# A change to a kernel

A Trainium2 kernel in raw Bass. Each change is traced through the code before it is run; then its result is given, and at the end why.

## The kernel

This version passes the check below. Parts that the changes do not touch are left out, as marked.

~~~python
import concourse.bass as bass
from concourse import mybir
F32 = mybir.dt.float32
F32R = mybir.dt.float32r
U8 = mybir.dt.uint8
ALU = mybir.AluOpType
ACT = mybir.ActivationFunctionType
AX = mybir.AxisListType
P = 128
EPS = 1e-5
FLT_MAX = 3.4028234663852886e38
HI, LO = 0, 1
PRODUCTS = ((HI, HI), (LO, HI), (HI, LO))
class Unit:
    def __init__(self, q, u):
        self.q, self.u = q, u
    def plus(self, d):
        return Unit(self.q + (self.u + d) // 2, (self.u + d) % 2)
    def slot(self):
        return (self.q % 2) * 2 + self.u
class Count:
    def __init__(self, nc, name, per, start=0):
        self.sem, self.per, self.start = nc.alloc_semaphore(name), per, start
    def after(self, unit, i):
        return unit.q * (2 * self.per) + (unit.u * self.per + self.start + i + 1)
    def wait(self, eng, unit, i):
        value = self.after(unit, i)
        if isinstance(value, int) and value <= self.start:
            return
        eng.wait_ge(self.sem, value)
class Tally:
    def __init__(self, nc, name, per):
        self.sem, self.per = nc.alloc_semaphore(name), per
    def wait(self, eng, block, i):
        value = block * self.per + (i + 1)
        if isinstance(value, int) and value <= 0:
            return
        eng.wait_ge(self.sem, value)
def build_block(nc, x, ctx, mask, qn_w, qn_b, cn_w, cn_b, n2_w, n2_b, q_w, kv_w, proj_w, proj_b,
                fc1_w, fc1_b, fc2_w, fc2_b, out):
    B, N, C = x.shape
    M = ctx.shape[1]
    HID = fc1_w.shape[1]
    H = 16
    D = C // H
    SCALE = D ** -0.5
    KT = C // P
    HG = P // D
    GM = HG * M
# ... lines 50 to 56 stand in the diff
    NB = B * N // TB
    JT = HID // P
    SETS = JT // 2
    assert B == 2 and N % UN == 0 and NU % 2 == 0 and NU >= 8 and NB >= 3 and SETS % 2 == 0 and NU == 16
    x_v = x.rearrange("b (n t p) c -> b p n t c", t=UT, p=P)
    mask_v = mask.rearrange("b (n t p) m -> b p n t m", t=UT, p=P)
    x2_dram = nc.dram_tensor("x2_scratch", [B * N, C], F32, kind="Internal").ap()
    x2_units = x2_dram.rearrange("(b n t p) c -> b p n t c", b=B, t=UT, p=P)
# ... lines 65 to 69 left out
    w2_scr = nc.dram_tensor("w2_scratch", [SETS, P, 4 * C], F32, kind="Internal").ap()
    base = 16512
    top = [base]
    def at(name, shape, dt, offset=None):
        size = 1 if dt is U8 else 4
        for s in shape[1:]:
            size *= s
        if offset is None:
            grain = 128 if size >= 1024 else 32
            offset = (top[0] + grain - 1) // grain * grain
            top[0] = offset + (size + 31) // 32 * 32
        return nc.alloc_sbuf_tensor_at(name, shape, dt, offset=offset)
    ident = at("ident", [P, P], F32)
# ... lines 83 to 86 left out
    region1 = top[0]
    wq = [at(f"wq{s}", [P, KT, C], F32R) for s in "hl"]
    xT = [at(f"xT{s}", [P, KT, UN], F32R) for s in "hl"]
    xhat = at("xhat", [P, UT, C], F32)
    kbd = [at(f"kbd{s}", [P, B, KT, GM], F32R) for s in "hl"]
    qT = [at(f"qT{s}", [P, KT, UN], F32R) for s in "hl"]
# ... lines 93 to 99 stand in the diff
    S1_at = top[0]
# ... lines 101 to 110 stand in the diff
    xr = at("xr", [P, 4, UT, C], F32)
    projb_at = top[0]
    projb = at("projb", [P, C], F32)
    S = [S0, S1]
# ... lines 115 to 118 left out
    assert xr_at % 128 == 0 and S0_at % 128 == 0 and PT_at % 128 == 0
    acc = [at(f"acc{t}", [P, C], F32) for t in range(BT - 3)]
    acc.append(at(f"acc{BT - 3}", [P, C], F32, offset=projb_at))
    acc += [at(f"acc{BT - 2 + i}", [P, C], F32, offset=xr_at + (2 * UT + i) * C * 4) for i in range(2)]
    fc2b = at("fc2b", [P, C], F32)
    region2 = top[0]
    kvw = at("kvw", [P, KT, 2 * C], F32)
    qraw = at("qraw", [P, KT, C], F32)
    praw = at("praw", [P, KT, C], F32)
    cx = at("cx", [P, B, C], F32)
    cxT = at("cxT", [P, KT, B, M], F32)
    rows = at("rows", [40, P], F32)
    cbn = at("cbn", [P, B, 6], F32)
    cmv = at("cmv", [P, B, 2], F32)
    cve = at("cve", [P, B], F32)
    crs = at("crs", [P, B], F32)
    end0 = top[0]
    top[0] = region2
    raw = at("raw", [P, KT, TB], F32)
    T1, T2, T4 = (at(f"T{i}", [P, 2, SB], F32) for i in (1, 2, 4))
    hring = [at(f"hring{i}", [P, C], F32) for i in range(2)]
    w1raw = at("w1raw", [P, 2, 2, 2 * P], F32)
    sums = at("sums", [P, 4, 2 * P], F32)
    ybuf_at = top[0]
# ... lines 143 to 147 left out
    end2 = top[0]
    assert end0 <= ybuf_at and end2 <= 229344, (end0, ybuf_at, end2)
    top[0] = ybuf_at
    nmax = at("nmax", [P, 2, UT, H], F32)
    esum = at("esum", [P, 2, UT, H], F32)
    rsum = at("rsum", [P, 2, UT, H], F32)
    top[0] = region1
    hop = [at(f"hop{i}", [P, 2, 2, SB], F32R) for i in range(7)]
    w2r = at("w2r", [P, 2, 2, 2, C], F32R)
    gT1_at = top[0]
    gT = [at("gT0", [P, 2, 2, TB], F32R, offset=PT_at), at("gT1", [P, 2, 2, TB], F32R)]
    assert top[0] >= S1_at
    w2raw = at("w2raw", [P, 2, C], F32)
    ybuf.append(at("ybuf3", [P, SB], F32))
    assert top[0] <= PT_at
    w1r = at("w1r", [P, 2, 7, 2, 2 * P], F32R, offset=S0_at)
    QNW, QNB, CNW, CNB, N2W, N2B, F1B = (4 * i for i in range(7))
    bank = [nc.alloc_psum_tensor(f"bank{i}", [P, 512], F32) for i in range(8)]
    bA, bS, bT, bV = bank[0:2], bank[2:4], bank[4:6], bank[6:8]
    bY, bX = bank[6:8], bank[4]
# ... lines 168 to 177 stand in the diff
    t_qbias, v_qbias, v_wscale, a_wq, v_wq, a_wp, v_wp = (sem(n) for n in ("t_qbias", "v_qbias", "v_wscale", "a_wq",
                                                                           "v_wq", "a_wp", "v_wp"))
    a_ctxT = sem("a_ctxT")
    d_qk = [sem(f"d_qw{k}") for k in range(KT)]
# ... lines 182 to 184 left out
    def count(name, per, start=0):
        return Count(nc, name, per, start)
    t_scores = count("t_scores", UT * KT)
    v_scores = count("v_scores", UT * KT, 2)
    v_max = count("v_max", UT)
    p_less = count("p_less", UT)
    a_exp = count("a_exp", UT)
# ... lines 192 to 202 stand in the diff
    a_xT = count("a_xT", UT)
    v_xT = count("v_xT", UT)
    t_q = count("t_q", UT, 1)
    a_q = count("a_q", UT)
    v_q = count("v_q", UT, 2)
    v_bn, v_mv, v_veps = count("v_bn", UT), count("v_mv", UT), count("v_veps", 1)
    p_rstd = count("p_rstd", 1)
    v_xhat = count("v_xhat", UT)
    p_projb = count("p_projb", UT)
    p_neg = count("p_neg", 1)
    counts1 = [v_scores, t_probT, a_probT, t_av, t_proj, v_res, t_q, v_q]
# ... lines 214 to 233 left out
    def f32(ap):
        return ap.bitcast(F32)
# ... lines 236 to 244 left out
    def pipeline(eng, step):
# ... lines 246 to 248 left out
        units(*LOOP, eng, lambda k: step(k, back=True, scores=True, front=True, norm=True))
        for n in range(LOOP[1], NU):
            step(static(n), back=True, scores=n + 1 < NU, front=n + 2 < NU, norm=n + 3 < NU,
                 norm2=NORM2.get(n), held=NORM2.get(n - 1), tail=n - (NU - 3) if n >= NU - 5 else None,
# ... lines 253 to 258 left out
    TILES = {1: (0, 1), 2: (2,), 3: (3, 4), 4: (5,), 5: (6, 7)}
    C_S4, C_S3, C_S2, C_S1, C_A11, C_A12, C_A22 = range(7)
    GROUPS = ((slice(C_A11, C_A22), w1raw[:, 0, :, :]), (slice(C_A22, 7), w1raw[:, 1, 1:2, :]),
              (slice(C_S1, C_A11), sums[:, C_S1:C_A11, :]), (slice(0, C_S1), sums[:, 0:C_S1, :]))
    FIRST, SECOND = slice(0, SB), slice(SB, TB)
# ... lines 264 to 267 left out
    M1, M2, M5, M6, M7, M3, M4 = range(7)
    MULS = ((C_A11, bank[0]), (C_A12, bank[1]), (C_S1, bank[2]), (C_S2, bank[3]), (C_S3, bank[5]), (C_S4, bank[0]),
            (C_A22, bank[1]))
    C11, U2, U3, U4, C12, C22, C21 = range(7)
    ADDS = ((0, M2, 1), (1, M6, 1), (2, M7, 1), (1, M5, 1), (1, M3, 1), (3, M5, 2), (2, M4, 2))
    GS = ((0, C11, 0, FIRST), (1, C12, 0, SECOND), (3, C22, 1, SECOND), (2, C21, 1, FIRST))
    def w2_in(s):
        return T1 if s == 0 else w2raw
    def w1_slot(s):
# ... lines 277 to 286 stand in the diff
        v = kbd[part][h * D:(h + 1) * D, :, 2 * h2:2 * h2 + 2, h * M:(h + 1) * M]
        return v.rearrange("p b g m -> p g b m")
    def key_psum(h2, h):
        return bank[4 + h2][h * D:(h + 1) * D, 0:2 * B * M].rearrange("p (g b m) -> p g b m", g=2, b=B)
# ... lines 291 to 293 left out
    def sync_program(sp):
# ... lines 295 to 300 left out
        sp.dma_start(cx[0:M, :, :], ctx.rearrange("b m c -> m b c")).then_inc(d_ctx, 16)
# ... lines 302 to 309 left out
        sp.dma_start(kvw[:, :, C:2 * C], kv_w[:, C:2 * C].rearrange("(k p) n -> p k n", p=P)).then_inc(d_vw, 16)
        sp.wait_ge(d_x[0], 16)
        load_x(static(2))
        sp.dma_start(praw[:, :, :], proj_w.rearrange("(k p) n -> p k n", p=P)).then_inc(d_pw, 16)
        sp.dma_start(projb[:, :], proj_b.rearrange("(a c) -> a c", a=1).to_broadcast([P, C])).then_inc(d_projb, 16)
        sp.wait_ge(d_x[1], 16)
        load_x(static(3))
# ... lines 317 to 322 stand in the diff
                         xr[:, bass.ds(k.slot(), 1), :, :]).then_inc(d_x2st, 16)
            if more:
                sp.wait_ge(d_x2st, k.q * 32 + (k.u * 16 + 16))
                load_x(k.plus(4))
                load_mask(k.plus(4))
# ... lines 328 to 331 left out
        def load_w1raw(s):
# ... lines 333 to 335 left out
            for half in range(2):
                sp.dma_start(w1raw[:, half, :, :].rearrange("p a (k n) -> p (a k) n", n=P),
                             fc1_v[s + half * SETS]).then_inc(d_w1raw, 16)
        def load_w2raw(s):
            if s == 0:
# ... lines 341 to 347 stand in the diff
                sp.dma_start(w2_in(s)[:, half, :], fc2_v[s + half * SETS]).then_inc(d_w2raw[s % 2], 16)
        def store_w1(s):
            v_w1.wait(sp, 0, 4 * s + 3)
            sp.dma_start(w1_scr[s], f32(w1r[:, w1_slot(s), :, :, :]).rearrange("p c d n -> p (c d n)")).then_inc(
# ... lines 352 to 367 left out
        def load_fc2b():
            sp.dma_start(fc2b[:, :], fc2_b.rearrange("(a c) -> a c", a=1).to_broadcast([P, C])).then_inc(d_fc2b, 16)
# ... lines 370 to 381 left out
        p_projb.wait(sp, last_unit, UT - 1)
# ... lines 383 to 390 left out
        step(last_unit, more=False)
        def block(b, before, first=False, last=False):
# ... lines 393 to 443 left out
    def gpsimd_program(pool):
        pool.memset(mhalf[:, :], -0.5).then_inc(p_half, 1)
        pool.memset(ident[:, :], 0.0).then_inc(p_ident, 1)
        pool.wait_ge(p_ident, 1)
        pool.affine_select(out=ident[:, :], in_=ident[:, :], compare_op=ALU.not_equal, fill=1.0, base=0,
                           pattern=[[-1, P]], channel_multiplier=1).then_inc(p_ident, 1)
        pool.memset(f32(kbd[LO][:, :, :, :]).rearrange("p a b c -> p (a b c)"), 0.0).then_inc(p_zkey, 1)
        pool.wait_ge(p_half, 1)
        def power(dst, src, n):
            return pool.tensor_tensor(dst, src, mhalf[0:n, 0:src.shape[1]], ALU.pow)
        def may_negate(n):
            pool.wait_ge(d_mask[n.u], n.q * 16 + 16)
            v_scores.wait(pool, n.plus(-2), UT * KT - 1)
# ... lines 457 to 459 left out
        def step(k, back=False, scores=False, front=False, norm=False, prep=None,
                 norm2=None, held=None, tail=None, bias=None):
# ... lines 462 to 464 left out
            def x_rstd():
                n = k.plus(3)
                v_veps.wait(pool, n, 0)
                v_xhat.wait(pool, n.plus(-1), UT - 1)
                power(rstd[:, :], veps[:, :], P).then_inc(p_rstd.sem, 1)
            def less_max(t):
                n = k.plus(1)
                v_max.wait(pool, n, t)
                v = S[n.u][:, t, :].rearrange("p (h m) -> p h m", h=H)
                pool.tensor_tensor(v, v, nmax[:, n.u, t, :].unsqueeze(2).to_broadcast([P, H, M]),
                                   ALU.add).then_inc(p_less.sem, 1)
            def probs(t):
                n = k.plus(1)
                v_rsum.wait(pool, n, t)
# ... lines 479 to 484 stand in the diff
                x_rstd()
# ... lines 486 to 491 stand in the diff
                return
            if prep == "scores":
                may_negate(k.plus(2))
                negative(k.plus(2))
# ... lines 496 to 502 left out
            if tail == -2:
                w1_sums(0)
            if tail == -1:
                hop_T(0, (0, 1))
            if tail == 0:
                hop_T(0, (2, 3))
            late = tail in (-2, -1, 0)
            if front:
                may_negate(k.plus(2))
            if back and not late and tail != 2:
                add_projb(k, 0)
            if front:
                negative(k.plus(2))
            if back and not late and tail != 2:
                add_projb(k, 1)
            if scores:
# ... lines 519 to 540 left out
        def w1_sums(s):
# ... lines 542 to 545 left out
            pool.tensor_tensor(sums[:, C_S3:C_S3 + 1, :], a11, a21, ALU.subtract).then_inc(p_sum.sem, 1)
            p_sum.wait(pool, 0, 4 * s)
            pool.tensor_tensor(sums[:, C_S2:C_S2 + 1, :], sums[:, C_S1:C_S1 + 1, :], a11,
                               ALU.subtract).then_inc(p_sum.sem, 1)
            p_sum.wait(pool, 0, 4 * s + 2)
            pool.tensor_tensor(sums[:, C_S4:C_S4 + 1, :], a12, sums[:, C_S2:C_S2 + 1, :],
                               ALU.subtract).then_inc(p_sum.sem, 1)
        def hop_T(b, which):
            if 0 in which:
# ... lines 555 to 557 left out
                pool.tensor_tensor(T1[:, :, :], B12, B11, ALU.subtract).then_inc(p_T.sem, 1)
            if 1 in which:
                pool.tensor_tensor(T3, B22, B12, ALU.subtract).then_inc(p_T.sem, 1)
            if 2 in which:
                p_T.wait(pool, b, 0)
                pool.tensor_tensor(T2[:, :, :], B22, T1[:, :, :], ALU.subtract).then_inc(p_T.sem, 1)
            if 3 in which:
                p_T.wait(pool, b, 2)
                pool.tensor_tensor(T4[:, :, :], B21, T2[:, :, :], ALU.subtract).then_inc(p_T.sem, 1)
        def w2_lo(s):
            a_w2.wait(pool, 0, s)
            pool.tensor_tensor(w2r[:, s % 2, :, LO, :], w2_in(s)[:, :, :], f32(w2r[:, s % 2, :, HI, :]),
                               ALU.subtract).then_inc(p_w2.sem, 1)
# ... lines 571 to 576 left out
        def block(b, before, first=False, last=False):
# ... lines 578 to 596 left out
    def scalar_program(act):
        for i in range(3, 7):
            load_row(act, i)
        act.dma_start(kvw[:, :, 0:C], kv_w[:, 0:C].rearrange("(k p) n -> p k n", p=P)).then_inc(d_kw, 16)
# ... lines 601 to 607 left out
        def q_row():
            act.wait_ge(t_qbias, 1)
            act.activation(qrow[0:1, :], bank[7][0:1, :], ACT.Copy, scale=SCALE).then_inc(a_qrow, 1)
        def wp_hi(k):
            if k == 0:
                act.wait_ge(d_pw, 16)
            act.activation(wp[HI][:, k, :], praw[:, k, :], ACT.Copy).then_inc(a_wp, 1)
        def values_out(b):
            act.wait_ge(t_vals, b + 1)
            act.activation(vtok[0:M, b, :], bank[6 + b][0:M, :], ACT.Copy).then_inc(a_vals, 1)
        act.wait_ge(p_half, 1)
        act.activation(qbias[:, :], mhalf[:, :], ACT.Copy)
        def ctxT_half():
            act.wait_ge(v_cols, 1)
            act.wait_ge(t_ctxT, 1)
            for k in range(KT):
                i = act.activation(cxT[:, k, 1, :], bank[3][:, k * M:(k + 1) * M], ACT.Identity,
                                   bias=cols[:, CNB + k:CNB + k + 1], scale=cols[:, CNW + k:CNW + k + 1])
            i.then_inc(a_ctxT, 1)
        def wq_hi(k):
            act.wait_ge(d_qk[k], 16)
            act.activation(wq[HI][:, k, :], qraw[:, k, :], ACT.Copy, scale=wscale[:, k:k + 1]).then_inc(a_wq, 1)
        def step(k, back=False, scores=False, front=False, norm=False, prep=None,
                 norm2=None, held=None, tail=None, bias=None):
            b, s, f = k, k.plus(1), k.plus(2)
            def x_hi(t):
                t_xT.wait(act, f, t)
                t_q.wait(act, f.plus(-1), UT - 1)
                act.activation(xT[HI][:, :, t * P:(t + 1) * P], bA[t][:, :].rearrange("p (k n) -> p k n", k=KT),
                               ACT.Copy).then_inc(a_xT.sem, 1)
            def q_hi(h):
                t_q.wait(act, f, h)
                for m in (2 * h, 2 * h + 1):
# ... lines 641 to 658 stand in the diff
                act.activation(v, v, ACT.Exp).then_inc(a_exp.sem, 1)
            if prep == "rows":
                return
            if prep == "q":
# ... lines 663 to 676 left out
                q_hi(0)
                q_hi(1)
                return
            if prep == "scores":
# ... lines 681 to 684 left out
                q_hi(0)
                exp_all(1)
                q_hi(1)
                values_out(1)
                return
            if front:
                x_hi(0)
                x_hi(1)
            if tail == 1:
                hop_hi(0, 0)
                hop_hi(0, 1)
# ... lines 696 to 732 stand in the diff
                w1_hi(0, 2)
                hop_hi(0, 3)
                w1_hi(0, 3)
            if tail == 2:
                hop_hi(0, 6)
# ... lines 738 to 740 left out
        def w1_hi(s, i):
            place, v = GROUPS[i]
            if i == 0:
                act.wait_ge(d_w1raw, 32 * (s + 1))
# ... lines 745 to 751 stand in the diff
            if i == 2:
                p_sum.wait(act, 0, 4 * s)
            if i == 3:
                p_sum.wait(act, 0, 4 * s + 3)
            act.activation(w1r[:, w1_slot(s), place, HI, :], v, ACT.Copy).then_inc(a_w1.sem, 1)
        def w2_hi(s):
# ... lines 758 to 761 left out
            act.activation(w2r[:, s % 2, :, HI, :], w2_in(s)[:, :, :], ACT.Copy).then_inc(a_w2.sem, 1)
        def h_raw(b, t):
# ... lines 764 to 766 left out
            bank_ = bA[0] if isinstance(b, int) and b == 0 else bX
            for k in range(KT):
                i = act.activation(raw[:, k, t * P:(t + 1) * P], bank_[:, k * P:(k + 1) * P], ACT.Identity,
                                   bias=cols[:, N2B + k:N2B + k + 1], scale=cols[:, N2W + k:N2W + k + 1])
            i.then_inc(a_raw.sem, 1)
        def hop_hi(b, i):
            if i == 0:
                a_raw.wait(act, b, BT - 1)
            if HOP_T[i] is not None:
                p_T.wait(act, b, HOP_T[i])
            if isinstance(b, int) and b == 0:
                if i == 0:
                    t_q.wait(act, last_unit, UT - 1)
                if i == 3:
                    t_scores.wait(act, last_unit, UT * KT - 1)
                if i == 6:
                    v_scores.wait(act, last_unit, UT * KT - 1)
            else:
                t_M.wait(act, b, i - 7)
            act.activation(hop[i][:, HI, :, :], HOPS[i], ACT.Copy).then_inc(a_hop.sem, 1)
        def m1_copy(b, s):
            t_M.wait(act, b, 7 * s + M1)
            v_glo.wait(act, b, 4 * (s - 1) + 1)
            act.activation(ybuf[1][:, :], bank[0][:, :], ACT.Copy).then_inc(a_cp.sem, 1)
        def gelu(b, s, i):
            n, add, half, v = GS[i]
# ... lines 793 to 799 left out
            act.activation(gT[s % 2][:, half, HI, v], y, ACT.Copy).then_inc(a_ghi.sem, 1)
        pipeline(act, step)
        def block(b, before, first=False, last=False):
            for s in range(SETS):
# ... lines 804 to 808 left out
                if first and s == 0:
                    t_proj.wait(act, last_unit, UT - 1)
# ... lines 811 to 836 left out
    def vector_program(dve):
        for c in counts1:
            dve.sem_inc(c.sem, c.start)
        dve.memset(f32(kbd[HI][:, :, :, :]).rearrange("p a b c -> p (a b c)"), 0.0).then_inc(v_zero, 1)
# ... lines 841 to 845 left out
        def ctx_variance():
# ... lines 847 to 851 left out
            dve.tensor_scalar(cve[0:M, :], cmv[0:M, :, 1], EPS, None, ALU.add).then_inc(v_cve, 1)
        def ctx_normed():
            dve.wait_ge(p_crs, 1)
# ... lines 855 to 863 left out
        def ctxT_half():
            dve.wait_ge(t_ctxT, 1)
            for k in range(KT):
                i = dve.tensor_scalar(cxT[:, k, 0, :], bank[2][:, k * M:(k + 1) * M],
                                      cols[:, CNW + k:CNW + k + 1], cols[:, CNB + k:CNB + k + 1], ALU.mult, ALU.add)
            i.then_inc(v_ctxT, 1)
        def wq_lo(k):
            dve.wait_ge(a_wq, k + 1)
            dve.scalar_tensor_tensor(out=wq[LO][:, k, :], in0=qraw[:, k, :], scalar=wscale[:, k:k + 1],
                                     in1=f32(wq[HI][:, k, :]), op0=ALU.mult, op1=ALU.subtract).then_inc(v_wq, 1)
# ... lines 874 to 876 left out
        def keys_lo(h2):
# ... lines 878 to 880 left out
            for h in range(HG):
                i = dve.tensor_tensor(key_block(LO, h2, h), key_psum(h2, h), f32(key_block(HI, h2, h)), ALU.subtract)
            i.then_inc(v_keys, 1)
        def proj_weights(tiles):
            for k in tiles:
                dve.wait_ge(a_wp, k + 1)
                dve.tensor_tensor(wp[LO][:, k, :], praw[:, k, :], f32(wp[HI][:, k, :]), ALU.subtract).then_inc(v_wp, 1)
        def step(k, back=False, scores=False, front=False, norm=False, prep=None,
                 norm2=None, held=None, tail=None, bias=None):
            b, s, f, n = k, k.plus(1), k.plus(2), k.plus(3)
            def masked(t, g_):
# ... lines 892 to 898 stand in the diff
                                  negm[:, s.u, t, :].unsqueeze(1).to_broadcast([P, HG, M]),
                                  ALU.add).then_inc(v_scores.sem, 1)
            def maximum(t):
                v_scores.wait(dve, s, (t + 1) * KT - 1)
                dve.tensor_reduce(nmax[:, s.u, t, :], S[s.u][:, t, :].rearrange("p (h m) -> p h m", h=H), AX.X,
                                  ALU.max, negate=True).then_inc(v_max.sem, 1)
            def x_lo(t):
                a_xT.wait(dve, f, t)
                v = slice(t * P, (t + 1) * P)
                dve.tensor_tensor(xT[LO][:, :, v], bA[t][:, :].rearrange("p (k n) -> p k n", k=KT),
                                  f32(xT[HI][:, :, v]), ALU.subtract).then_inc(v_xT.sem, 1)
            def q_lo(h):
                a_q.wait(dve, f, h)
                for m in (2 * h, 2 * h + 1):
                    i = dve.scalar_tensor_tensor(out=qT[LO][:, m, :], in0=bA[h][:, (m % 2) * UN:(m % 2 + 1) * UN],
# ... lines 914 to 923 stand in the diff
                                  ALU.add).then_inc(v_esum.sem, 1)
            def recip(t):
                v_esum.wait(dve, s, t)
                dve.reciprocal(rsum[:, s.u, t, :], esum[:, s.u, t, :]).then_inc(v_rsum.sem, 1)
            def stats(tiles=range(UT)):
                if tiles[0] == 0:
                    dve.wait_ge(d_x[n.u], n.q * 16 + 16)
                for t in tiles:
                    dve.bn_stats(bnst[:, t, :], xr[:, bass.ds(n.slot(), 1), t, :]).then_inc(v_bn.sem, 1)
            def variance():
                for t in range(UT):
# ... lines 935 to 943 stand in the diff
            def residual(t):
                t_proj.wait(dve, b, t)
                p_projb.wait(dve, b, t)
                v = xr[:, bass.ds(b.slot(), 1), t, :]
                dve.tensor_tensor(v, proj_bank(t, scores)[:, :].unsqueeze(1), v, ALU.add).then_inc(v_res.sem, 1)
# ... lines 949 to 958 left out
            if prep == "q":
                ctxT_half()
                n = f
                normed()
                n = k.plus(3)
# ... lines 964 to 984 left out
            if prep == "scores":
# ... lines 986 to 991 left out
                for g_ in range(KT):
                    masked(1, g_)
# ... lines 994 to 996 left out
                q_lo(0)
                exp_sum(1)
                recip(1)
                q_lo(1)
                return
            if scores:
                masked(0, 0)
                masked(0, 1)
            if front:
                x_lo(0)
                x_lo(1)
            if tail == 1:
                hop_lo(0, 0)
            if scores:
# ... lines 1011 to 1017 left out
            if scores:
                masked(1, 0)
                masked(1, 1)
# ... lines 1021 to 1026 stand in the diff
                variance()
# ... lines 1028 to 1061 stand in the diff
                y_add(0, 0, U2)
                hop_lo(0, 5)
            if scores:
                exp_sum(1)
                recip(1)
            if tail == 1:
                w1_lo(0, 0)
            if tail == 2:
                w1_lo(1, 0)
                w1_lo(1, 1)
            if back:
                residual(0)
            if tail == 1:
                hop_lo(0, 1)
            if tail == 2:
                hop_lo(0, 6)
            if back:
                residual(1)
            if tail == 1:
                w1_lo(0, 1)
                w1_lo(0, 2)
                hop_lo(0, 2)
        def w1_lo(s, i):
            place, v = GROUPS[i]
            a_w1.wait(dve, 0, 4 * s + i)
            dve.tensor_tensor(w1r[:, w1_slot(s), place, LO, :], v, f32(w1r[:, w1_slot(s), place, HI, :]),
                              ALU.subtract).then_inc(v_w1.sem, 1)
        def hop_lo(b, i):
            a_hop.wait(dve, b, i)
            dve.tensor_tensor(hop[i][:, LO, :, :], HOPS[i], f32(hop[i][:, HI, :, :]), ALU.subtract).then_inc(v_hop.sem, 1)
# ... lines 1092 to 1110 left out
        def g_lo(b, s, i):
            n, _, half, v = GS[i]
            a_ghi.wait(dve, b, 4 * s + i)
            dve.tensor_tensor(gT[s % 2][:, half, LO, v], ybuf[n][:, :], f32(gT[s % 2][:, half, HI, v]),
                              ALU.subtract).then_inc(v_glo.sem, 1)
# ... lines 1116 to 1121 left out
        def block(b, before, first=False, last=False):
# ... lines 1123 to 1127 left out
            for s in range(SETS):
                tiles = () if last else TILES.get(s, ())
# ... lines 1130 to 1163 left out
                if len(tiles) > 0:
                    h_stats(b + 1, tiles[0])
                    v_hbn.wait(dve, b + 1, tiles[0])
# ... lines 1167 to 1189 left out
                if len(tiles) > 1:
                    h_stats(b + 1, tiles[1])
                    v_hbn.wait(dve, b + 1, tiles[1])
# ... lines 1193 to 1215 left out
    def tensor_program(pe):
        pe.wait_ge(p_ident, 2)
# ... lines 1218 to 1222 left out
        pe.transpose(bank[7][:, 0:40], rows[:, :], ident[0:40, 0:40]).then_inc(t_cols, 1)
# ... lines 1224 to 1261 left out
        def step(k, back=False, scores=False, front=False, norm=False, prep=None,
                 norm2=None, held=None, tail=None, bias=None):
            b, s, f = k, k.plus(1), k.plus(2)
            def score(t, g_):
                i = t * KT + g_
# ... lines 1267 to 1271 left out
                if prep is None and i == 1:
                    v_res.wait(pe, k.plus(-1), 0)
                for n, (w, d) in enumerate(PRODUCTS):
                    mm = pe.matmul(s_bank(i, prep)[:, 0:GM], qT[d][:, g_, t * P:(t + 1) * P], kbd[w][:, s.u, g_, :],
                                   start=(n == 0), stop=(n == 2))
                mm.then_inc(t_scores.sem, 1)
            def x_T(t):
                v_xhat.wait(pe, f, t)
                v_q.wait(pe, f.plus(-1), t)
                if t == 0 and held is not None:
                    a_raw.wait(pe, 0, held)
                for c in range(KT):
                    mm = pe.transpose(bA[t][:, c * P:(c + 1) * P], xhat[:, t, c * P:(c + 1) * P], ident[:, :])
                mm.then_inc(t_xT.sem, 1)
            def q(m):
                if m == 0:
                    v_xT.wait(pe, f, UT - 1)
                n = 0
                for c in range(KT):
                    for w, d in PRODUCTS:
                        mm = pe.matmul(bA[m // 2][:, (m % 2) * UN:(m % 2 + 1) * UN], wq[w][:, c, m * P:(m + 1) * P],
                                       xT[d][:, c, :], start=(n == 0), stop=(n == 3 * KT - 1))
# ... lines 1294 to 1336 stand in the diff
            if prep == "q":
                ctx_T()
                q_bias(0)
                keys(0)
# ... lines 1341 to 1352 left out
            if prep == "scores":
# ... lines 1354 to 1361 left out
                for g_ in range(KT):
                    score(1, g_)
# ... lines 1364 to 1368 left out
            if scores and prep is None:
                score(0, 0)
                score(0, 1)
            if front and prep is None:
                x_T(0)
                x_T(1)
            if back:
# ... lines 1376 to 1381 stand in the diff
            if front:
                q(0)
            if scores and prep is None:
                score(1, 0)
# ... lines 1386 to 1415 stand in the diff
            if back:
                proj(0)
                proj(1)
        def mul(b, s, i, first=False):
            if s == 0:
                v_hop.wait(pe, b, i)
            if first:
                v_w1.wait(pe, 0, 4 * s + (0, 0, 2, 3, 3, 3, 3)[i])
            elif i == M1:
                pe.wait_ge(d_w1[w1_slot(s)], load_count(b, s))
            if first and s == 0:
                if i == M1:
                    v_q.wait(pe, last_unit, 0)
                elif i == M2:
                    v_q.wait(pe, last_unit, 1)
                elif i == M5:
                    v_scores.wait(pe, last_unit, UT * KT - 1)
# ... lines 1433 to 1439 stand in the diff
                v_c.wait(pe, b, 7 * (s - 1) + C21)
            elif i == M5:
                v_c.wait(pe, b, 7 * (s - 1) + C22)
            elif i == M6:
                v_c.wait(pe, b, 7 * (s - 1) + U2)
            elif i == M7:
                v_c.wait(pe, b, 7 * (s - 1) + U3)
            elif i == M3:
                a_cp.wait(pe, b, s)
            else:
                v_c.wait(pe, b, 7 * s + C11)
            c, bank_ = MULS[i]
            for kk in range(2):
                for n, (w, d) in enumerate(PRODUCTS):
                    mm = pe.matmul(bank_[:, :], w1r[:, w1_slot(s), c, w, kk * P:(kk + 1) * P], hop[i][:, d, kk, :],
                                   start=(kk == 0 and n == 0), stop=(kk == 1 and n == 2))
            mm.then_inc(t_M.sem, 1)
        def h_T(b, t):
            v_hhat.wait(pe, b, t)
            a_raw.wait(pe, b, t - 1)
            bank_ = bA[0] if isinstance(b, int) and b == 0 else bX
            for c in range(KT):
                mm = pe.transpose(bank_[:, c * P:(c + 1) * P], hring[t % 2][:, c * P:(c + 1) * P], ident[:, :])
            mm.then_inc(t_hT.sem, 1)
# ... lines 1464 to 1468 left out
        def fc2(b, s, t, first=False):
# ... lines 1470 to 1473 left out
            if first and s == 0 and t == 0:
                v_res.wait(pe, last_unit, UT - 1)
            v_acc.wait(pe, b, BT * s + t - 2)
            n = 0
            for j in range(2):
                for w, d in PRODUCTS:
                    mm = pe.matmul(bY[t % 2][:, :], gT[s % 2][:, j, d, t * P:(t + 1) * P], w2r[:, s % 2, j, w, :],
                                   start=(n == 0), stop=(n == 5))
                    n += 1
            mm.then_inc(t_fc2.sem, 1)
        pipeline(pe, step)
        def block(b, before, first=False, last=False):
# ... lines 1486 to 1490 left out
            for s in range(SETS):
                tiles = () if last else TILES.get(s, ())
# ... lines 1493 to 1517 left out
def kernel(**inputs):
# ... lines 1519 to 1523 left out
    for name in INPUTS:
        a = np.ascontiguousarray(inputs[name])
        arrays[f"in_{name}"] = a
        args.append(nc.dram_tensor(f"in_{name}", a.shape, mybir.dt.from_np(a.dtype), kind="ExternalInput").ap())
    args.append(nc.dram_tensor("out_0", inputs["x"].shape, F32, kind="ExternalOutput").ap())
    build_block(nc, *args)
    return run_bass_kernel_spmd(nc, [arrays], core_ids=[0]).results[0]["out_0"]
~~~

## The check

Each version is built for the chip and then run in the instruction-level simulator with its race detector on. The run must end, and the outputs must be finite and agree with the reference within bounds. A version can fail by a data race, a semaphore race, a deadlock, NaN or inf, wrong values, a read of memory that it has not written, or a refusal by the build. The simulator fills memory that was never written with NaN and refuses most reads of bytes that still belong to an earlier tile. The race detector takes semaphore waits and drains, with what follows from them, as order. Queue order serves between TensorE's matmuls and transposes, except in the row-tile case below; on another engine it does not order a compute instruction's write after an earlier compute instruction's read, whatever the distance. It also counts as data races, when nothing orders them, two engines on one PSUM bank and 32-partition quadrant, reads included; two matmuls from different row tiles of one tiling mode into one bank and quadrant; and two Pool instructions in which different Q7 cores both read or both write the same 16 partitions, the cores being counted from each operand's start partition. A wait on an engine's compute instruction covers its earlier compute instructions. Most reads of SBUF or PSUM bytes last written under another tensor's name are refused, padding included.

## Change 1, to the kernel above

~~~diff
--- before.py
+++ after.py
@@ -50,7 +50,11 @@
     UT = 2
     UN = UT * P
     NU = B * N // UN
-    assert KT == 4 and HG * P == 512
+    PR = 2
+    START = [min(i * P, 2 * GM - P) for i in range(-(-2 * GM // P))]
+    CH = len(START)
+    TR = 3
+    assert KT == 4 and H == PR * 2 * HG and CH == 5
     SB = 512
     TB = 2 * SB
     BT = TB // P
@@ -93,7 +97,8 @@
     mask_in = at("mask_in", [P, 2, UT, M], U8)
     negm = at("negm", [P, 2, UT, M], F32)
     wp = [at(f"wp{s}", [P, KT, C], F32R) for s in "hl"]
-    vtok = at("vtok", [P, B, C], F32)
+    vbd1 = at("vbd1", [P, PR, 3 * HG, D], F32)
+    top[0] += B * C * 4 - PR * 3 * HG * D * 4
     qrow = at("qrow", [1, C], F32, offset=top[0])
     aT = [at(f"aT{s}", [P, KT, UN], F32R) for s in "hl"]
     top[0] = (top[0] + 127) // 128 * 128
@@ -101,10 +106,15 @@
     S1 = at("S1", [P, UT, H * M], F32)
     top[0] = (top[0] + 127) // 128 * 128
     PT_at = top[0]
-    PT = at("PT", [P, H, UN], F32)
+    PT = at("PT", [P, PR, CH, UN], F32)
+    top[0] += H * UN * 4 - PR * CH * UN * 4
     top[0] = (top[0] + 127) // 128 * 128
     S0_at = top[0]
     S0 = at("S0", [P, UT, H * M], F32)
+    vbd0 = at("vbd0", [P, PR, 3 * HG, D], F32)
+    assert top[0] <= S0_at + 7 * 4 * P * 4
+    vtok = at("vtok", [P, B, C], F32)
+    vbd = [vbd0, vbd1]
     xr_at = S0_at + 2 * 7 * 4 * P * 4 - 2 * UT * C * 4
     assert top[0] <= xr_at
     top[0] = xr_at
@@ -168,10 +178,11 @@
     def sem(name):
         return nc.alloc_semaphore(name)
     d_rows, d_ctx, d_kw, d_vw, d_pw, d_projb = (sem(f"d_{n}") for n in ("rows", "ctx", "kw", "vw", "pw", "projb"))
+    d_vbd = [sem("d_vbd0"), sem("d_vbd1")]
     d_x = [sem("d_x0"), sem("d_x1")]
     d_mask = [sem("d_mask0"), sem("d_mask1")]
     d_x2st = sem("d_x2st")
-    p_ident, p_half, p_crs = (sem(f"p_{n}") for n in ("ident", "half", "crs"))
+    p_ident, p_half, p_zero, p_crs = (sem(f"p_{n}") for n in ("ident", "half", "zero", "crs"))
     t_cols, v_cols, v_cve, v_ctx, t_ctxT, v_ctxT = (sem(n) for n in
                                                     ("t_cols", "v_cols", "v_cve", "v_ctx", "t_ctxT", "v_ctxT"))
     t_keys, a_keys, v_keys, t_vals, a_vals = (sem(n) for n in ("t_keys", "a_keys", "v_keys", "t_vals", "a_vals"))
@@ -192,11 +203,11 @@
     v_esum = count("v_esum", UT)
     v_rsum = count("v_rsum", UT)
     p_prob = count("p_prob", UT)
-    t_probT = count("t_probT", KT * UT, 1)
-    a_probT = count("a_probT", KT * UT, 2)
-    t_av = count("t_av", KT, 1)
-    a_av = count("a_av", KT)
-    v_av = count("v_av", KT)
+    t_probT = count("t_probT", PR * TR, 1)
+    a_probT = count("a_probT", PR * TR, 3)
+    t_av = count("t_av", PR, 1)
+    a_av = count("a_av", PR)
+    v_av = count("v_av", PR)
     t_proj = count("t_proj", UT, 1)
     v_res = count("v_res", UT, 2)
     t_xT = count("t_xT", UT)
@@ -277,10 +288,26 @@
         return (s + 1) % 2
     def load_count(block, s):
         return (block - 1) * (16 * SETS // 2) + 16 * (s // 2 + 1)
+    PIECES = []
+    for odd in range(2):
+        for h in range(HG):
+            head0 = odd * GM + h * M
+            for i in range(CH):
+                own0 = START[i - 1] + P if i else 0
+                r0, r1 = max(head0, own0), min(head0 + M, START[i] + P)
+                if r0 < r1:
+                    PIECES.append((odd, h, i, r0, r1, head0 >= own0))
+    FIRSTS = [x for x in PIECES if x[5]]
+    SECONDS = [x for x in PIECES if not x[5]]
+    cut_heads = [[x[1] for x in SECONDS if x[0] == odd] for odd in range(2)]
+    PIECES = ([x for x in FIRSTS if x[0] == 0] + [x for x in SECONDS if x[0] == 0]
+              + [x for x in FIRSTS if x[0] == 1 and x[1] in cut_heads[1]] + [x for x in SECONDS if x[0] == 1]
+              + [x for x in FIRSTS if x[0] == 1 and x[1] not in cut_heads[1]])
+    assert len(FIRSTS) == 2 * HG and sorted(x[1] for x in SECONDS) == list(range(HG))
     def s_bank(i, prep):
         return bS[i % 2] if prep is None else (bS + bT)[i % 4]
     def proj_bank(t, scores):
-        return bS[1] if t == 0 and scores else bV[t]
+        return bV[1] if t == 1 else bS[1] if scores else bT[0]
     last_unit = static(NU - 1)
     last_even = static(NU - 2)
     def key_block(part, h2, h):
@@ -317,6 +344,15 @@
         for n in (2, 3):
             p_neg.wait(sp, static(n - 2), 0)
             load_mask(static(n))
+        sp.wait_ge(p_zero, 2)
+        for b in range(B):
+            sp.wait_ge(a_vals, b + 1)
+            for n, (odd, h, i, r0, r1, _) in enumerate(PIECES):
+                head0 = odd * GM + h * M
+                sp.dma_start(
+                    vbd[b][r0 - START[i]:r1 - START[i], :, n, :],
+                    vtok[r0 - head0:r1 - head0, b, :].rearrange(
+                        "p (a o n) -> p a o n", a=PR, n=P)[:, :, odd, h * D:(h + 1) * D]).then_inc(d_vbd[b], 16)
         def step(k, more=True):
             v_res.wait(sp, k, UT - 1)
             sp.dma_start(x2_units[k.u][:, bass.ds(k.q, 1), :, :],
@@ -341,7 +377,7 @@
                 v_hop.wait(sp, 0, 2)
                 p_T.wait(sp, 0, 2)
             elif s == 1:
-                t_probT.wait(sp, last_unit, KT * UT - 1)
+                t_probT.wait(sp, last_unit, PR * TR - 1)
             else:
                 p_w2.wait(sp, 0, s - 1)
             for half in range(2):
@@ -479,6 +515,8 @@
                 v = S[n.u][:, t, :].rearrange("p (h m) -> p h m", h=H)
                 pool.tensor_tensor(v, v, rsum[:, n.u, t, :].unsqueeze(2).to_broadcast([P, H, M]),
                                    ALU.mult).then_inc(p_prob.sem, 1)
+            def zero_values(b):
+                pool.memset(vbd[b][:, :, :, :].rearrange("p a b c -> p (a b c)"), 0.0).then_inc(p_zero, 1)
             if prep == "rows":
                 pool.wait_ge(v_cve, 1)
                 power(crs[0:M, :], cve[0:M, :], M).then_inc(p_crs, 1)
@@ -486,6 +524,8 @@
                 return
             if prep == "q":
                 v_xhat.wait(pool, k.plus(2), UT - 1)
+                zero_values(0)
+                zero_values(1)
                 may_negate(k.plus(2))
                 negative(k.plus(2))
                 x_rstd()
@@ -641,18 +681,21 @@
                     i = act.activation(qT[HI][:, m, :], bA[h][:, (m % 2) * UN:(m % 2 + 1) * UN], ACT.Identity,
                                        bias=qbias[:, m:m + 1])
                 i.then_inc(a_q.sem, 1)
-            def prob_out(g_):
-                if g_ == 0:
-                    t_av.wait(act, b.plus(-1), KT - 1)
+            def prob_out(pair):
+                if pair == 0:
+                    t_av.wait(act, b.plus(-1), PR - 1)
                 for t in range(UT):
-                    t_probT.wait(act, b, g_ * UT + t)
-                    act.activation(PT[0:M, g_ * HG:(g_ + 1) * HG, t * P:(t + 1) * P],
-                                   bT[t][0:M, :].rearrange("p (h n) -> p h n", h=HG), ACT.Copy).then_inc(a_probT.sem, 1)
-            def av_hi(g_):
-                if g_ == 0:
+                    t_probT.wait(act, b, pair * TR + t)
+                    act.activation(PT[:, pair, 0:4, t * P:(t + 1) * P], bT[t][:, :].rearrange("p (c n) -> p c n", c=4),
+                                   ACT.Copy).then_inc(a_probT.sem, 1)
+                t_probT.wait(act, b, pair * TR + 2)
+                act.activation(PT[:, pair, 4, :], bV[1][:, 0:UN], ACT.Copy).then_inc(a_probT.sem, 1)
+            def av_hi(pair):
+                if pair == 0:
                     t_proj.wait(act, b.plus(-1), UT - 1)
-                t_av.wait(act, b, g_)
-                act.activation(aT[HI][:, g_, :], bV[g_ % 2][:, 0:UN], ACT.Copy).then_inc(a_av.sem, 1)
+                t_av.wait(act, b, pair)
+                act.activation(aT[HI][:, 2 * pair:2 * pair + 2, :], bV[0][:, :].rearrange("p (g n) -> p g n", g=2),
+                               ACT.Copy).then_inc(a_av.sem, 1)
             def exp_all(t):
                 p_less.wait(act, s, t)
                 v = S[s.u][:, t, :]
@@ -696,37 +739,35 @@
                 hop_hi(0, 2)
             if back:
                 prob_out(0)
-                prob_out(1)
             if front:
                 q_hi(0)
+            if tail == 2:
+                m1_copy(0, 0)
             if tail == 1:
                 w1_hi(0, 0)
                 w1_hi(0, 1)
-            if tail == 2:
-                m1_copy(0, 0)
-            if back:
+            if back and (tail == 1 or tail == 2):
                 av_hi(0)
-                prob_out(2)
             if scores:
                 exp_all(0)
+            if back and not (tail == 1 or tail == 2):
+                av_hi(0)
+            if back:
+                prob_out(1)
             if tail == 2:
                 hop_hi(0, 4)
-            if back:
+                hop_hi(0, 5)
+            if tail == 1:
                 av_hi(1)
-                prob_out(3)
-            if tail == 2:
-                hop_hi(0, 5)
-            if back:
-                av_hi(2)
             if scores:
                 exp_all(1)
+            if front:
+                q_hi(1)
+            if back and tail != 1:
+                av_hi(1)
             if tail == 2:
                 w1_hi(1, 0)
                 w1_hi(1, 1)
-            if back:
-                av_hi(3)
-            if front:
-                q_hi(1)
             if norm2 is not None:
                 h_raw(0, norm2)
             if tail == 1:
@@ -745,7 +786,7 @@
                 if s == 0:
                     act.wait_ge(d_x2st, 16 * (NU - 2))
                 elif s == 1:
-                    t_probT.wait(act, last_even, KT * UT - 1)
+                    t_probT.wait(act, last_even, PR * TR - 1)
                 else:
                     t_M.wait(act, 0, 7 * (s - 2) + 6)
                     act.wait_ge(d_w1st[w1_slot(s)], 16 * (s // 2))
@@ -892,7 +933,7 @@
                 i = t * KT + g_
                 if i == 0:
                     p_neg.wait(dve, s, 0)
-                    t_probT.wait(dve, s.plus(-2), KT * UT - 1)
+                    t_probT.wait(dve, s.plus(-2), PR * TR - 1)
                 t_scores.wait(dve, s, i)
                 dve.tensor_tensor(S[s.u][:, t, g_ * GM:(g_ + 1) * GM].rearrange("p (h m) -> p h m", h=HG),
                                   s_bank(i, prep)[:, 0:GM].rearrange("p (h m) -> p h m", h=HG),
@@ -914,10 +955,11 @@
                                                  scalar=qbias[:, m:m + 1], in1=f32(qT[HI][:, m, :]),
                                                  op0=ALU.add, op1=ALU.subtract)
                 i.then_inc(v_q.sem, 1)
-            def av_lo(g_):
-                a_av.wait(dve, b, g_)
-                dve.tensor_tensor(aT[LO][:, g_, :], bV[g_ % 2][:, 0:UN], f32(aT[HI][:, g_, :]),
-                                  ALU.subtract).then_inc(v_av.sem, 1)
+            def av_lo(pair):
+                a_av.wait(dve, b, pair)
+                v = slice(2 * pair, 2 * pair + 2)
+                dve.tensor_tensor(aT[LO][:, v, :], bV[0][:, :].rearrange("p (g n) -> p g n", g=2),
+                                  f32(aT[HI][:, v, :]), ALU.subtract).then_inc(v_av.sem, 1)
             def exp_sum(t):
                 a_exp.wait(dve, s, t)
                 dve.tensor_reduce(esum[:, s.u, t, :], S[s.u][:, t, :].rearrange("p (h m) -> p h m", h=H), AX.X,
@@ -935,9 +977,9 @@
                     dve.bn_aggr(mv[:, t, :], bnst[:, t, :]).then_inc(v_mv.sem, 1)
                 v_mv.wait(dve, n, UT - 1)
                 dve.tensor_scalar(veps[:, :], mv[:, :, 1], EPS, None, ALU.add).then_inc(v_veps.sem, 1)
-            def normed(tiles=range(UT)):
+            def normed():
                 p_rstd.wait(dve, n, 0)
-                for t in tiles:
+                for t in range(UT):
                     t_xT.wait(dve, n.plus(-1), t)
                     dve.tensor_scalar(xhat[:, t:t + 1, :], xr[:, bass.ds(n.slot(), 1), t, :], mv[:, t, 0:1],
                                       rstd[:, t:t + 1], ALU.subtract, ALU.mult).then_inc(v_xhat.sem, 1)
@@ -1021,6 +1063,8 @@
             if norm:
                 stats()
                 v_bn.wait(dve, n, UT - 1)
+            if tail == 1:
+                av_lo(0)
             if scores:
                 masked(1, 2)
             if norm:
@@ -1028,34 +1072,28 @@
             if scores:
                 masked(1, 3)
                 maximum(1)
+            if tail == 1:
+                av_lo(1)
             if tail == 2:
                 w1_lo(0, 3)
                 hop_lo(0, 3)
-            if back:
+            if front:
+                q_lo(0)
+            if back and tail != 1:
                 av_lo(0)
             if tail == 2:
                 y_add(0, 0, C11)
-            if front:
-                q_lo(0)
-            if tail == 1:
-                av_lo(1)
             if scores:
                 exp_sum(0)
                 recip(0)
             if norm2 is not None:
                 h_normed(0, norm2)
+            if tail == 2:
+                hop_lo(0, 4)
+            if norm:
+                normed()
             if back and tail != 1:
                 av_lo(1)
-            if tail == 2:
-                hop_lo(0, 4)
-            if back:
-                av_lo(2)
-            if norm:
-                normed((0,))
-            if back:
-                av_lo(3)
-            if norm:
-                normed((1,))
             if front:
                 q_lo(1)
             if tail == 2:
@@ -1294,43 +1332,45 @@
                         n += 1
                 if m % 2:
                     mm.then_inc(t_q.sem, 1)
-            def prob_T1(g_, t):
-                if g_ == 0:
-                    p_prob.wait(pe, b, t)
-                a_probT.wait(pe, b, g_ * UT + t - 2)
-                for h in range(HG):
-                    r = (g_ * HG + h) * M
-                    mm = pe.transpose(bT[t][0:M, h * P:(h + 1) * P], S[b.u][:, t, r:r + M], ident[:, :])
+            def prob_T(pair):
+                for t in range(UT):
+                    if pair == 0:
+                        p_prob.wait(pe, b, t)
+                    a_probT.wait(pe, b, (pair - 1) * TR + t)
+                    for i in range(4):
+                        r = pair * 2 * GM + START[i]
+                        mm = pe.transpose(bT[t][:, i * P:(i + 1) * P], S[b.u][:, t, r:r + P], ident[:, :])
+                    mm.then_inc(t_probT.sem, 1)
+                a_probT.wait(pe, b, (pair - 1) * TR + 2)
+                if pair == 0:
+                    pe.wait_ge(a_vals, B)
+                    v_res.wait(pe, b.plus(-1), 1)
+                for t in range(UT):
+                    r = pair * 2 * GM + START[4]
+                    mm = pe.transpose(bV[1][:, t * P:(t + 1) * P], S[b.u][:, t, r:r + P], ident[:, :])
                 mm.then_inc(t_probT.sem, 1)
-            def prob_T(g_):
-                for t in range(UT):
-                    prob_T1(g_, t)
-            def av(g_):
-                if g_ == 0:
-                    pe.wait_ge(a_vals, b.u + 1)
-                a_probT.wait(pe, b, g_ * UT + UT - 1)
-                if g_ == 1:
-                    v_res.wait(pe, b.plus(-1), 1)
-                elif g_ > 1:
-                    v_av.wait(pe, b, g_ - 2)
-                for h in range(HG):
+            def av(pair):
+                if pair == 0:
+                    pe.wait_ge(d_vbd[b.u], 16 * len(PIECES))
+                else:
+                    v_av.wait(pe, b, 0)
+                a_probT.wait(pe, b, pair * TR + TR - 1)
+                for n, (odd, h, i, r0, r1, first) in enumerate(PIECES):
                     r = slice(h * D, (h + 1) * D)
-                    mm = pe.matmul(bV[g_ % 2][r, 0:UN], vtok[0:M, b.u, g_ * P + h * D:g_ * P + (h + 1) * D],
-                                   PT[0:M, g_ * HG + h, :], start=True, stop=True, tile_position=(0, h * D))
+                    mm = pe.matmul(bV[0][r, odd * UN:(odd + 1) * UN], vbd[b.u][:, pair, n, :], PT[:, pair, i, :],
+                                   start=first, stop=(not first or h not in cut_heads[odd]), tile_position=(0, h * D))
                 mm.then_inc(t_av.sem, 1)
             def proj(t):
-                n = 0
+                bank_ = proj_bank(t, scores)
                 if t == 0 and scores:
                     v_scores.wait(pe, s, UT * KT - 1)
-                elif t == 0:
-                    v_av.wait(pe, b, KT - 2)
-                for c in range(KT):
-                    if t == 0:
-                        v_av.wait(pe, b, c)
-                    for w, d in PRODUCTS:
-                        mm = pe.matmul(proj_bank(t, scores)[:, :], aT[d][:, c, t * P:(t + 1) * P], wp[w][:, c, :],
-                                       start=(n == 0), stop=(n == 3 * KT - 1))
-                        n += 1
+                terms = [(c, w, d) for pair in range(PR) for lo in (HI, LO) for c in (2 * pair, 2 * pair + 1)
+                         for w, d in PRODUCTS if d == lo]
+                for n, (c, w, d) in enumerate(terms):
+                    if t == 0 and c % 2 == 0 and w == HI:
+                        (a_av, v_av)[d].wait(pe, b, c // 2)
+                    mm = pe.matmul(bank_[:, :], aT[d][:, c, t * P:(t + 1) * P], wp[w][:, c, :],
+                                   start=(n == 0), stop=(n == len(terms) - 1))
                 mm.then_inc(t_proj.sem, 1)
             if prep == "rows":
                 return
@@ -1376,6 +1416,7 @@
                 prob_T(0)
             if tail == 2:
                 mul(0, 0, M1, first=True)
+                mul(0, 0, M2, first=True)
             if scores and prep is None:
                 score(0, 2)
                 score(0, 3)
@@ -1386,30 +1427,24 @@
                 score(1, 1)
             if front:
                 q(1)
-            if back:
+            if tail == 1:
+                av(0)
                 prob_T(1)
             if scores and prep is None:
                 score(1, 2)
                 score(1, 3)
-            if tail == 2:
-                mul(0, 0, M2, first=True)
-            if back:
+            if back and tail != 1:
                 av(0)
-                prob_T(2)
+                prob_T(1)
             if front:
                 q(2)
+                q(3)
             if tail == 2:
                 mul(0, 0, M5, first=True)
             if back:
                 av(1)
-                prob_T(3)
-                av(2)
-            if front:
-                q(3)
             if tail == 2:
                 mul(0, 0, M6, first=True)
-            if back:
-                av(3)
             if norm2 is not None:
                 v_q.wait(pe, f, 0)
                 h_T(0, norm2)
@@ -1433,7 +1468,7 @@
                 elif i == M6:
                     v_res.wait(pe, last_even, 0)
                 elif i == M7:
-                    a_probT.wait(pe, last_unit, KT * UT - 1)
+                    a_probT.wait(pe, last_unit, PR * TR - 1)
             if i == M1:
                 v_c.wait(pe, b, 7 * (s - 1) + C12)
             elif i == M2:
~~~

### Trace

1. The hunks, in order.
   - Constants PR=2, START, CH, TR=3.
   - vbd1 takes vtok's place. PT becomes [P,PR,CH,UN] plus padding. vbd0 and vtok go behind S0.
   - New semaphores d_vbd[2] and p_zero. t_probT, a_probT, t_av, a_av and v_av get new periods, and a_probT a new start.
   - PIECES; proj_bank; 24 SP DMAs from vtok to vbd; a load_w2raw index.
   - Pool: zero_values.
   - ACT: prob_out, av_hi and their order.
   - DVE: av_lo, normed and their order.
   - PE: prob_T, av, proj, their order, M2 earlier, and an M7 index.

2. Shapes. KT=4 gives C=512, D=32, HG=4. CH==5 needs 512 < 8M <= 640. Taking M=77: GM=308, START=[0,128,256,384,488], owned starts 0,128,256,384,512.
   - Odd 0: h0 in chunk 0; h1 cut over 0/1 (77–128, 128–154); h2 in 1; h3 cut over 1/2 (231–256, 256–308).
   - Odd 1: h0 cut over 2/3 (308–384, 384–385); h1 in 3; h2 cut over 3/4; h3 in 4.
   - That is 8 firsts and 4 seconds with h = 1,3,0,2, so the assert holds and 12 = 3*HG slots exactly.

3. Bytes. vbd is 2*12*32*4 = 3072 and vtok was 4096, so `top[0] += 4096 - 3072` restores the top. PT is 10240 and is padded to 16384. S0 is 9856 (77*128), so vbd0 occupies S0_at+9856..12928, within 14336. vtok ends at 17024, and xr_at is S0_at+28672-8192 = 20480. Both asserts hold and nothing later moves.

4. Who writes vbd before av reads it? Pool zeroes all 128 partitions (`p_zero`). SP waits p_zero >= 2 and a_vals >= b+1, then issues 12 DMAs, each adding 16. PE waits `16 * len(PIECES)` = 192, the full total, so no partial count can pass. The source view a,o,n selects columns a*256+odd*128+h*32, which is head a*8+odd*4+h. Rows r0-head0 stay under 77, the part that values_out writes. Slots n are disjoint. No stale or unwritten byte is read.

5. Is the matmul right? Row r-START[i] of PT chunk i is key column r of the pair, and the transposes fill all 128 rows from S columns up to 616+488+128 = 1232. The 24 overlapping rows of chunk 4 meet zeros in vbd. The values are finite and correct.

6. Does one group's start clear another in bank 6? The Trainium skill (PSUM) says the flag clears bits over bank × quadrant, not data. Quadrant 1: odd 0 h1 start, its second, then odd 1 h1 start. Quadrant 0: odd 0 h0 start, odd 1 h0 start, its second. No start falls between a first and its second. Only column tiles differ, so there is one row tile. Closed.

7. a_probT numbers: start 3, six per unit (t0, t1, chunk 4, twice). For pair 0, `(pair - 1) * TR + t` is -3, -2, and then -1 for chunk 4. These are the previous unit's indices 3, 4, 5, the copies out of banks 4, 5, 7. For unit 0 the values are 1, 2, 3, met by the start. Pair 1 waits for indices 0, 1, 2. av(pair) waits for index 2 or 5, the last copy of its pair. t_av for unit -1 gives -4+2+1+1+1 = 1, its start; t_probT for unit -1 gives 1 as well.

8. Bank 7: chunk 4 against proj(1) and the prep values. Chunk 4 of pair 0 waits a_vals B and `v_res.wait(pe, b.plus(-1), 1)`, the DVE read of the previous proj(1). proj(1) follows av(1), which waited for index 5, the last ACT read. Ordered.

9. Bank 6: av(0) of the next unit has no direct wait for av_lo(1). In the preceding proj(0), the terms with c=0,2 and d=LO wait v_av(b,0) and v_av(b,1), on PE, earlier. av_lo follows a_av, so both readers are done. av(1) waits v_av(b,0). Unit 0 is covered by a_vals B in prob_T(0).

10. proj(0) without scores (n=15) uses bank 4. ACT's last read there is index 3, and av(1) waited for 5. Later h_T(1,t) in bX waits v_hhat, which on DVE follows residual(0). M6 in bank 3 waits v_res(last_even,0), still the last proj there. M7 in bank 5 waits index 5, past index 4.

11. SBUF reuse.
    - PT: pair 0 waits t_av of the previous unit's last pair.
    - aT: av_hi(0) waits t_proj of the previous unit.
    - S: masked waits t_probT(s-2,5), after the last transpose.
    - qT: q(1) follows score(1,1) and q(3) follows score(1,3), so q_hi overwrites safely.
    - vtok under w1r slot 1, its first bytes under slot 0: first written by w1_hi(0,3) at n=14. ACT has waited on t_av of earlier units, behind d_vbd.
    - vbd0 under slot 0: w1_hi(1,0) comes after av_hi(1) of unit 15, so after all av of unit 14.
    - vbd1 under gT1: the block's first gelu stands after `t_proj.wait(act, last_unit, UT - 1)`.

12. Deadlock in a steady step? PE: scores, x_T, prob_T(0), scores, q(0), scores, q(1), scores, av(0), prob_T(1), q(2), q(3), av(1), proj. ACT: prob_out(0), q_hi(0), exp_all(0), av_hi(0), prob_out(1), exp_all(1), q_hi(1), av_hi(1). DVE reaches maximum(1) before q_lo(0) and av_lo(0). exp_sum(0) needs ACT's exp_all(0), which precedes av_hi(0). av(1) needs av_lo(0) and ACT's prob_out(1); normed and av_lo(1) follow. No cycle.

13. n=14 (front false). DVE's av_lo(0) precedes masked(1,2). av(0) on PE stands after score(1,1), which needs masked(0,3). ACT's av_hi(0) stands before exp_all(0). Then prob_T(1), score(1,2) (needs masked(1,0)), score(1,3), av(1) (needs v_av 0). ACT's exp_all(0) before av_hi(1) needs p_less(0), hence maximum(0). Its call is in left-out lines, and no printed line there changes.

14. n=15. PE: prob_T(0), M1, M2, av(0), prob_T(1), M5, av(1), M6. M2 needs hop_lo(0,1) and w1_lo(0,0), both done by DVE at n=14. M5 needs hop 2 and w1 group 2, also from n=14. M6 needs hop_lo(0,3) and w1_lo(0,3), which precede av_lo(0). y_add C11 overwrites the rsum area: prob_T(0) had waited p_prob for both t, so Pool's reads are finished. y_add C11 needs M2, early on PE. No cycle.

15. SP: the vbd DMAs stand before the first step(k), which waits v_res. Their own waits (p_zero, a_vals) come from the prep steps, and the V-weight load is earlier on SP. No loop.

16. Every suspicion closes. The riskiest new access is the chunk 4 transpose into bank 7, shared with proj(1) and prep. `v_res.wait(pe, b.plus(-1), 1)`, `pe.wait_ge(a_vals, B)` and the a_probT wait close it. The left-out lines leave some doubt; the expectation is that the version passes.

Verdict before the run: it passes the check (chance of passing: 86 in 100).

### Result

The version passed the check. It also gave the right result on a Trainium2 chip.

## Why change 1 passed

A near version failed with a data race:

~~~text
PsumBankConflict: PSUM bank conflict (core 0): PE WRITE(bank7) and the earlier Activation READ(bank7) both use PSUM bank 7, partitions 0-31, and nothing orders them: the earlier instruction is Activation instruction #43 and engine PE is only synchronized with Activation instructions through #42.
Prior Instruction I-1362 : ACT Activation wait:S[t_vals]>=2 out=[dt.float32@vtok_75_set+512:[[1024, 77], [1, 512]]] in=[dt.float32@bank7_set:[[512, 77], [1, 512]], 0, 1, 0] func=ActivationFunctionType.Copy  update:S[a_vals]++1
[cut]
~~~

From that version to this one:

~~~diff
--- before.py
+++ after.py
@@ -300,5 +300,8 @@
     FIRSTS = [x for x in PIECES if x[5]]
     SECONDS = [x for x in PIECES if not x[5]]
-    PIECES = FIRSTS + SECONDS
+    cut_heads = [[x[1] for x in SECONDS if x[0] == odd] for odd in range(2)]
+    PIECES = ([x for x in FIRSTS if x[0] == 0] + [x for x in SECONDS if x[0] == 0]
+              + [x for x in FIRSTS if x[0] == 1 and x[1] in cut_heads[1]] + [x for x in SECONDS if x[0] == 1]
+              + [x for x in FIRSTS if x[0] == 1 and x[1] not in cut_heads[1]])
     assert len(FIRSTS) == 2 * HG and sorted(x[1] for x in SECONDS) == list(range(HG))
     def s_bank(i, prep):
@@ -1341,4 +1344,5 @@
                 a_probT.wait(pe, b, (pair - 1) * TR + 2)
                 if pair == 0:
+                    pe.wait_ge(a_vals, B)
                     v_res.wait(pe, b.plus(-1), 1)
                 for t in range(UT):
@@ -1352,9 +1356,8 @@
                     v_av.wait(pe, b, 0)
                 a_probT.wait(pe, b, pair * TR + TR - 1)
-                split = [x[:2] for x in SECONDS]
                 for n, (odd, h, i, r0, r1, first) in enumerate(PIECES):
                     r = slice(h * D, (h + 1) * D)
                     mm = pe.matmul(bV[0][r, odd * UN:(odd + 1) * UN], vbd[b.u][:, pair, n, :], PT[:, pair, i, :],
-                                   start=first, stop=(not first or (odd, h) not in split), tile_position=(0, h * D))
+                                   start=first, stop=(not first or h not in cut_heads[odd]), tile_position=(0, h * D))
                 mm.then_inc(t_av.sem, 1)
             def proj(t):
~~~

The place most easily broken is bank 7. The change moves the chunk-4 transposes there: `pe.transpose(bV[1][:, t * P:(t + 1) * P], ...)`. During preparation, `values_out(1)` on ScalarE still copies `bank[6 + b][0:M, :]`, that is bank 7, into vtok.

For the first unit, the wait `v_res.wait(pe, b.plus(-1), 1)` is met by v_res's starting count, and the a_probT wait by its own, so neither covers that copy. `pe.wait_ge(a_vals, B)` under `if pair == 0:` does: both value copies have then completed.

The near version lacks that line. Its message names a PE write of bank 7 against the ACT read that writes `vtok_75_set` and updates `a_vals`, with PE synchronized only through ACT instruction #42 while the read is #43. The PE instruction is not named; likely it is the first chunk-4 transpose. The rule is the race detector's, in the message, and the Trainium skill's PSUM page gives the same bank and quadrant collision.

The near version also ordered PIECES as `FIRSTS + SECONDS`. There the odd-1 start for a head falls between the odd-0 start and its second piece in the same bank and quadrant, which the PSUM page says clears the first group's bits. The new order closes each cut head before the next start in its quadrant. That fault was not run alone.

The trace in hindsight. The forecast was right. Step 8 decided it, naming `pe.wait_ge(a_vals, B)` for the prep values in bank 7; step 6 closed the accumulation order. Recounted with M=77, the twelve pieces, the chunk starts, 3072 and 12928 bytes and the a_probT values all hold.

Step 11 is true but terse at "ACT has waited on t_av of earlier units, behind d_vbd": SP's vtok reads for batch 1 are covered by d_vbd[1], which av of an odd unit awaits; this does hold by unit 14, so the conclusion and the words stand. 

M=77 was inferred, since the shapes are not printed; the message's `[1024, 77]` supports it. Step 13 rested on left-out lines for maximum(0). The pass settles the doubts about step 13 and deadlock in the simulator; the version also gave the right result on the chip.

To carry over. When a change moves a new write into a PSUM bank and quadrant that another engine's preparation code also used, check the first trip: a wait met by a counter's starting value does not cover that code, so semaphore waits or drains, with what follows from them, have to cover the preparation's last reader there.
